# A change to a kernel

A Trainium2 kernel in raw Bass. Each change is traced through the code before it is run; then its result is given, and at the end why.

## The inputs

The reference program's inputs, by name, type and shape:

~~~text
x: float32 [4, 256, 128]
ctx_1024: float32 [4, 256, 128]
mask_1x1xSxS2_ik0: int32 [1, 1, 256, 256]
mask_BxS2_bk0: bool [4, 256]
L0_xattn_w_q: float32 [128, 128]
L0_xattn_b_q: float32 [128]
L0_xattn_w_k: float32 [128, 128]
L0_xattn_b_k: float32 [128]
L0_xattn_w_v: float32 [128, 128]
L0_xattn_b_v: float32 [128]
L0_xattn_w_o: float32 [128, 128]
L0_xattn_b_o: float32 [128]
L0_ffn_classifier_weight: float32 [40, 128]
L0_ffn_e_score_correction_bias: float32 [40]
L0_ffn_gate_up_proj: float32 [40, 128, 128]
L0_ffn_down_proj: float32 [32, 128, 64]
L1_xattn_Wq: float32 [128, 128]
L1_xattn_bq: float32 [128]
L1_xattn_Wk: float32 [128, 128]
L1_xattn_bk: float32 [128]
L1_xattn_Wo: float32 [128, 128]
L1_xattn_bo: float32 [128]
L1_ffn_scale: float32 [128]
L1_ffn_centroids: float32 [8, 128]
L1_ffn_up_w: float32 [8, 128, 512]
L1_ffn_down_w: float32 [8, 256, 128]
~~~

## The kernel

This version passes the check below. Parts that the changes do not touch are left out, as marked.

~~~python
import math
from contextlib import ExitStack
import numpy as np
import concourse.bass as bass
from concourse import mybir
F32 = mybir.dt.float32
F32R = mybir.dt.float32r
BF16 = mybir.dt.bfloat16
I32 = mybir.dt.int32
U8 = mybir.dt.uint8
ALU = mybir.AluOpType
ACT = mybir.ActivationFunctionType
AX = mybir.AxisListType
P = 128
B, S, D = 4, 256, 128
T = B * S
TILES = T // P
QT = S // P
H0, DK = 16, 8
PAIRS = H0 // 2
# ... lines 21 to 25 left out
UNITS = 16
CHUNK = UNITS * P
GROUPS, GT = 2, 512
# ... lines 29 to 37 left out
DOWN_LAG = 3
N_DENSE = GROUPS * UNITS
LOW_ON_DVE = N_DENSE - 1
HID = CHUNK // E1
BLOCKS = GT // P + E1 - 1
ROW = 264
# ... lines 44 to 48 left out
for _name, _n in (("bq", 1), ("bqr", 1), ("bk", 1), ("bkr", 1), ("wq", D), ("wqr", D), ("wk", D), ("wkr", D),
                  ("wv", D), ("wo", D), ("wq1", D), ("wk1", D), ("wo1", D), ("cls", E_ALL), ("cent", E1),
                  ("bq1", 1), ("bk1", 1), ("scale", 1)):
# ... lines 52 to 57 left out
def misc_uses():
    uses = []
    for s in range(SLOTS):
        uses += [t for t in slot_tasks(s) if t[0] in MISC_READER]
    for n in range(2 * N_DENSE):
# ... lines 63 to 87 stand in the diff
        return [("kproj", 0), ("xT", 0), ("qproj", 0), ("kproj", 1), ("xT", 1), ("qproj", 1), ("vproj", 0)]
    if s == PAIRS - 1:
        tasks.append(("vproj", 1))
    for b in range(B):
        for name, at in PREP.items():
            if b > 1 and s == PAIRS * (b - 2) + at:
# ... lines 94 to 98 left out
def tail_tasks(s, b):
    return [(name, b) for name, at in TAIL.items() if s == PAIRS * b + B_START + PAIRS + 1 + at]
def unit_tasks(n, late):
# ... lines 102 to 110 stand in the diff
    uses = misc_uses()
    k = uses.index(task)
    return sum(1 for t in uses[:k + 1] if MISC_READER[t[0]] == MISC_READER[task[0]])
def build(nc, x, ctx_t, ctx_tok, mask_q, mask_k, pad, small, rows, experts, ident, rope, sel, sort, fill, out):
    with ExitStack() as ctx:
        def sb(name, shape, dt=F32):
            return ctx.enter_context(nc.sbuf_tensor(name, shape, dt))
        def sem(name):
            return ctx.enter_context(nc.semaphore(name))
        psum = ctx.enter_context(nc.psum_tensor("psum", [P, 8, 512], F32))
        row_blocks = [nc.dram_tensor(f"row_blocks{g}", [BLOCKS * P, ROW], F32, kind="Internal").ap() for g in range(GROUPS)]
# ... lines 122 to 136 left out
        ropet = sb("ropet", [P, 4, S])
# ... lines 138 to 143 left out
        late = sb("late", [P, 4096])
# ... lines 145 to 148 left out
        xnT = sb("xnT", [P, 2, S])
        early = sb("early", [P, 6144])
# ... lines 151 to 180 left out
        cls32 = xnT
        wT = sb("wT", [P, T], BF16)
        ws0 = sb("ws0", [P, 3, 2, CHUNK], F32R)
        we = big[:, :].rearrange("p (h n) -> p h n", h=2)
        xs = sb("xs", [P, 2, T], F32R)
# ... lines 186 to 195 stand in the diff
        pT1 = [[halves[1][:, a, :].rearrange("p (k q) -> p k q", k=QT) for a in range(2)],
               [ctxn[:, :, :, :].rearrange("p a t d -> p (a t d)").rearrange("p (k q) -> p k q", k=QT), ctxnT[:, :, :]]]
        nm1 = sb("nm1", [P, 2, QT])
        sum1 = sb("sum1", [P, 2, QT])
        row_tok = late[:, 0:4 * ROW].rearrange("p (t c) -> p t c", c=ROW)
        sortc = sb("sortc", [P, SORT_COLS])
        row_blk = [t.rearrange("p (j c) -> p j c", c=ROW) for t in (
            early[:, 2560:2560 + BLOCKS * ROW],
            late[:, 4 * ROW:4 * ROW + BLOCKS * ROW])]
# ... lines 205 to 207 left out
        place_i = sb("place_i", [P, GROUPS, 4], I32)
        token_i = sb("token_i", [P, GROUPS, BLOCKS], I32)
        weight_i = sb("weight_i", [P, GROUPS, BLOCKS], I32)
# ... lines 211 to 223 left out
        so_le = so[:, 160:160 + BLOCKS * E1].rearrange("p (j e) -> p j e", e=E1)
        so_n, so_first, so_end = so[:, 248:256], so[:, 256:264], so[:, 264:272]
        so_expert = so[:, 276:276 + BLOCKS]
        in_x, in_x1, in_xrest, in_ctx0, in_ctx, in_qkw, in_small, in_ident, in_rope, in_ropek, in_mask, in_rows, in_pad, in_late = (
            sem(n) for n in ("in_x", "in_x1", "in_xrest", "in_ctx0", "in_ctx", "in_qkw", "in_small", "in_ident", "in_rope", "in_ropek",
                             "in_mask", "in_rows", "in_pad", "in_late"))
        ones_rows = sem("ones_rows")
        in_raw = [sem(f"in_raw{i}") for i in range(12)]
        scratch_k = [sem(f"scratch_k{b}") for b in range(B)]
        scratch_q = [sem(f"scratch_q{b}") for b in range(B)]
        stack_in = [sem(f"stack_in{b}") for b in range(B)]
        maxrow_in = [sem(f"maxrow_in{b}") for b in range(B)]
        out_done = sem("out_done")
        in_sort, filled, rows_out, out_rows = (sem(n) for n in ("in_sort", "filled", "rows_out", "out_rows"))
        blocks_in = [[sem(f"blocks_in{g}{c}") for c in range(2)] for g in range(GROUPS)]
        place_ready, weight_ready, token_ready = (sem(n) for n in ("place_ready", "weight_ready", "token_ready"))
        blk_u, blk_h, blk_y, blk_xhi, blk_silu, blk_hid, blk_hhi, blk_hlo, blk_out = (
            sem(n) for n in ("blk_u", "blk_h", "blk_y", "blk_xhi", "blk_silu", "blk_hid", "blk_hhi", "blk_hlo", "blk_out"))
        dve_self, pool_self, act_self = sem("dve_self"), sem("pool_self"), sem("act_self")
        misc_full, misc_dve, misc_act = sem("misc_full"), sem("misc_dve"), sem("misc_act")
        consts_ready, masks_ready, norm_stats, normed = (sem(n) for n in ("consts_ready", "masks_ready", "norm_stats", "normed"))
        maxes_read = sem("maxes_read")
        hidden_ready, up_read, nm1_ready, dve_consts, qk_ready, routed, x4_ready = (
            sem(n) for n in ("hidden_ready", "up_read", "nm1_ready", "dve_consts", "qk_ready",
                             "routed", "x4_ready"))
        last_lo_ready, csum_done = sem("last_lo_ready"), sem("csum_done")
        rw_ready, skip_normed, rms_ready, shift_ready = (
            sem(n) for n in ("rw_ready", "skip_normed", "rms_ready", "shift_ready"))
        rstd_ready, qks_ready, pool_consts, wsplit, lo_ready, acc4_ready = (
            sem(n) for n in ("rstd_ready", "qks_ready", "pool_consts", "wsplit", "lo_ready", "acc4_ready"))
        exps_done, pv_evicted, act_exp_rt, silu_ready, hi_ready, y_evicted, whi_ready, xsq_done, qhi_ready = (
            sem(n) for n in ("exps_done", "pv_evicted", "act_exp_rt", "silu_ready", "hi_ready", "y_evicted",
                             "whi_ready", "xsq_done", "qhi_ready"))
        notfull_done, scores_max, scores_exp, pv_done, gates_done, wb_done, y_done = (
            sem(n) for n in ("notfull_done", "scores_max", "scores_exp", "pv_done", "gates_done", "wb_done", "y_done"))
# ... lines 259 to 264 left out
        def small_w(name):
            return sm[:, SM[name][0]:SM[name][1]]
# ... lines 267 to 291 left out
        def _(sp):
# ... lines 293 to 296 left out
            sp.dma_start(id32[:, :], ident).then_inc(in_ident, 16)
            sp.dma_start(sm[:, 0:SMALL_QK], small[:, 0:SMALL_QK]).then_inc(in_qkw, 16)
            sp.dma_start(ctxT[:, 0:S], ctx_t[:, 0:S]).then_inc(in_ctx0, 16)
            sp.dma_start(ropet[:, 2:4, :], rope[:, 2:4, :]).then_inc(in_ropek, 16)
            sp.dma_start(maskq_i[:, 0, :, :], mask_q).then_inc(in_mask, 16)
            sp.dma_start(maskq_i[:, 1, :, :], mask_k).then_inc(in_mask, 16)
            sp.dma_start(ropet[:, 0:2, :], rope[:, 0:2, :]).then_inc(in_rope, 16)
            x_batches(1, 2, in_x1)
            sp.dma_start(ctxT[:, S:T], ctx_t[:, S:T]).then_inc(in_ctx, 16)
            sp.dma_start(sm[:, SMALL_QK:SMALL], small[:, SMALL_QK:SMALL]).then_inc(in_small, 16)
            sp.dma_start(rowb[:, :], rows.to_broadcast([P, ROWS])).then_inc(in_rows, 16)
            def late_loads():
                x_batches(2, B, in_xrest)
                sp.dma_start(sg[:, :, :], sel[:, 0:1024]).then_inc(in_late, 16)
                sp.dma_start(h32[:, :, :], sel[:, 1024:2048]).then_inc(in_late, 16)
                sp.dma_start(pad8, pad.to_broadcast([P, T])).then_inc(in_pad, 16)
                sp.dma_start(ctxk[:, :, :], ctx_tok.rearrange("(t p) d -> p t d", p=P)).then_inc(in_late, 16)
            def stack_batch(b):
# ... lines 315 to 320 left out
                def read_both(t, r, first):
                    src = qk_scratch[b, r, t].rearrange("l (d j) q -> (l d) (j q)", j=PAIRS)
                    sp.dma_start(rows_of(t, r, first), src).then_inc(stack_in[b], 16)
                def read_turned(r):
                    src = qk_scratch[b, r, 0].rearrange("l (d j) q -> l d (j q)", j=PAIRS)
                    for half in range(2):
                        sp.dma_start(rows_of(0, r, 16)[8 * half:8 * (half + 1), :], src[1 - half]).then_inc(stack_in[b], 16)
                sp.wait_ge(qks_ready, 2 * b + 1)
                write(1, scratch_k[b])
                sp.wait_ge(scratch_k[b], 32)
                if b >= 3:
                    sp.wait_ge(scores_exp, PAIRS * (b - 2))
                read_both(1, 0, 0)
                sp.wait_ge(qks_ready, 2 * b + 2)
# ... lines 335 to 338 left out
                sp.wait_ge(scratch_q[b], 32)
# ... lines 340 to 342 left out
            def maxrow_batch(b):
                sp.wait_ge(misc_dve, misc_reads(("maxT", b)))
                for r in range(2):
                    sp.dma_start(stacks[64 * r + 32:64 * r + 33, 0, b % 3, :, :].bitcast(F32),
# ... lines 347 to 352 left out
                            late_loads()
                    if name == "maxT":
                        maxrow_batch(b)
# ... lines 356 to 362 stand in the diff
                sp.dma_start(row_blk[g][:, 0:4, :], blocks_of[:, 0:4, :]).then_inc(blocks_in[g][0], 16)
                sp.dma_start(row_blk[g][:, 4:BLOCKS, :], blocks_of[:, 4:BLOCKS, :]).then_inc(blocks_in[g][1], 16)
        @block.gpsimd
        def _(pool):
# ... lines 367 to 380 left out
            def inv_sqrt(n, at):
                pool.wait_ge(norm_stats, n + 1)
                then(nc.gpsimd.tensor_scalar_add(veps[:, at, :], mv[:, at, :, 1], LN_EPS))
                nc.gpsimd.tensor_tensor(rstd[:, at, :], veps[:, at, :], half[:, 0, :], ALU.pow).then_inc(rstd_ready, 1)
# ... lines 385 to 436 left out
            def late_task(name, b):
                if name == "oproj":
                    inv_sqrt(ln_index(1, b), ln_index(1, b) % 2)
                if name in ("part0", "part1", "part2"):
                    split_routing(b, int(name[-1]))
                if name == "yT":
                    inv_sqrt_group(ln_index(2, b))
                if name == "oproj1":
                    rms_factor(b)
                if name == "skip":
                    inv_sqrt_group(ln_index(3, b))
                    skip_shift(b)
                if name == "rank":
                    pool.wait_ge(skip_normed, 2 * (b + 1))
                    if b == 0:
                        pool.wait_ge(wsplit, 24)
                    else:
# ... lines 454 to 467 stand in the diff
                        late_task(name, b)
                if n < LOW_ON_DVE:
                    pool.wait_ge(hi_ready, n + 1)
                    nc.gpsimd.tensor_tensor(hs(n)[:, 1, :], h32[:, n % 2, :], hs(n)[:, 0, :].bitcast(F32),
                                            ALU.subtract).then_inc(lo_ready, 1)
# ... lines 473 to 488 stand in the diff
            def unpack_selectors():
                act.wait_ge(in_late, 48)
                nc.scalar.copy(seln[:, 0:8, :], sg[:, :, :].rearrange("p a (b n) -> p (a b) n", n=P))
# ... lines 492 to 509 left out
            def evict(task, dst, src, bias=None):
                act.wait_ge(misc_full, misc_index(task) + 1)
                if bias is None:
                    nc.scalar.copy(dst, src).then_inc(misc_act, 1)
                else:
                    nc.scalar.activation(dst, src, ACT.Identity, bias=bias).then_inc(misc_act, 1)
            def misc_task(name, b):
                task = (name, b)
                m = misc_bank(task) if name in MISC_READER else None
                if name == "xT":
                    evict(task, xnT[:, b % 2, :], m[:, 0:S])
# ... lines 521 to 526 left out
                elif name == "ctxT":
                    evict(task, ctxnT[:, b % 2, :], m[:, 0:S])
                elif name == "logits":
                    act.wait_ge(misc_dve, misc_reads(task))
                    for t in range(QT):
                        last = nc.scalar.activation(rt_e[:, t, :], rt_s[:, t, :], ACT.Exp,
# ... lines 533 to 539 stand in the diff
                    evict(task, q1T[b][:, :, :].rearrange("p b q -> p (b q)"), m, small_w("bq1"))
                elif name in ("s1", "s1_"):
                    k = int(name == "s1_")
                    act.wait_ge(nm1_ready, 2 * b + k + 1)
                    for t in range(QT):
# ... lines 545 to 552 stand in the diff
                    act.wait_ge(shift_ready, b + 1)
                    a = int(name != "dist")
                    for t in range(QT):
# ... lines 556 to 558 left out
                elif name == "xT4":
                    act.wait_ge(misc_dve, misc_reads(task))
                    nc.scalar.activation(xsq[:, :, :], cls32[:, :, :], ACT.Square).then_inc(xsq_done, 1)
                elif name in ("xb0", "xb1", "xb2"):
                    c = int(name[-1])
                    n_cols = P * (min(4 * c + 4, BLOCKS) - 4 * c)
                    act.wait_ge(misc_full, misc_index(task) + 1)
                    if b == 1:
                        act.wait_ge(blk_u, BLOCKS)
                    nc.scalar.activation(xbT[c][:, 0, 0:n_cols], m[:, 0:n_cols], ACT.Identity,
                                         scale=small_w("scale")).then_inc(blk_xhi, 1)
# ... lines 570 to 602 left out
            for n in range(N_DENSE):
                act.wait_ge(gates_done, n + 1)
# ... lines 605 to 612 left out
                if n == UNITS + DOWN_LAG - 1:
                    act.wait_ge(y_done, UNITS)
                    nc.scalar.copy(yT[:, :], psum[:, 5, :]).then_inc(y_evicted, 1)
                for late in range(2):
                    for name, b in unit_tasks(n, late):
                        misc_task(name, b)
            hidden_high(N_DENSE - 1)
            act.wait_ge(y_done, N_DENSE)
            act.wait_ge(misc_full, misc_index(("yT", 0)) + 1)
            nc.scalar.copy(yT[:, :], psum[:, 5, :]).then_inc(y_evicted, 1)
# ... lines 623 to 629 stand in the diff
                        act.wait_ge(blk_u, n + 1)
                        if n >= 2:
                            act.wait_ge(blk_hid, n - 1)
                        nc.scalar.activation(sg[:, n % 2, 0:HID], psum[:, n % 2, 0:HID], ACT.Silu).then_inc(blk_silu, 1)
                    if 1 <= i <= BLOCKS:
                        n = BLOCKS * g + i - 1
# ... lines 636 to 642 stand in the diff
            own = [0]
            def then(ins):
                own[0] += 1
                ins.then_inc(dve_self, 1)
                dve.wait_ge(dve_self, own[0])
            def norm_begin(at, src):
                for t in range(QT):
                    last = nc.vector.bn_stats(stats[:, at, t, :], src[:, t, :])
                then(last)
                for t in range(QT):
                    last = nc.vector.bn_aggr(mv[:, at, t, :], stats[:, at, t, :])
# ... lines 654 to 702 left out
            def misc_task(name, b):
# ... lines 704 to 709 left out
                if name in ("qproj", "kproj"):
# ... lines 711 to 713 left out
                    nc.vector.scalar_tensor_tensor(rot[:, b % 2, t, 1, :], m[:, S:2 * S], small_w(names[1]),
                                                   ropet[:, 2 * t + 1, :], ALU.add,
                                                   ALU.mult).then_inc(misc_dve, 1)
                    dve.wait_ge(misc_dve, misc_reads(task))
# ... lines 718 to 725 left out
                elif name == "vproj":
# ... lines 727 to 732 left out
                    last.then_inc(misc_dve, 1)
# ... lines 734 to 736 left out
                elif name == "maxT":
                    nc.vector.tensor_copy(maxrow[:, b % 2, :], m[0:16, 0:S]).then_inc(misc_dve, 1)
                    dve.wait_ge(misc_dve, misc_reads(task))
                elif name in ("ctx0", "ctx1"):
# ... lines 741 to 743 left out
                    nc.vector.tensor_tensor(ctxn[:, b % 2, t, :].rearrange("p (h d) -> p h d", d=DK), v[:, :, 0:DK],
                                            rden[:, t, :].unsqueeze(2).to_broadcast([P, H0, DK]),
                                            ALU.mult).then_inc(misc_dve, 1)
                elif name == "oproj":
                    then(nc.vector.tensor_tensor(x_in[:, 2 * b:2 * b + 2, :], x_in[:, 2 * b:2 * b + 2, :],
                                                 rowb[:, ROW_BO:ROW_BO + D].unsqueeze(1).to_broadcast([P, QT, D]), ALU.add))
                    nc.vector.tensor_tensor(xres[:, b % 2, :, :], x_in[:, 2 * b:2 * b + 2, :],
                                            m[:, 0:QT * D].rearrange("p (t d) -> p t d", t=QT), ALU.add).then_inc(misc_dve, 1)
                    dve.wait_ge(misc_dve, misc_reads(task))
# ... lines 753 to 755 left out
                elif name == "xT2":
# ... lines 757 to 759 left out
                    nc.vector.tensor_tensor(xs[:, 1, cols], m[:, 0:S], xs[:, 0, cols].bitcast(F32),
                                            ALU.subtract).then_inc(misc_dve, 1)
                elif name == "logits":
                    then(nc.vector.tensor_copy(rt_s[:, :, :], m[:, 0:64 * QT].rearrange("p (t e) -> p t e", t=QT)[:, :, 0:E_ALL]))
                    nc.vector.tensor_reduce(rt_neg[:, :], m[:, 0:64 * QT].rearrange("p (t e) -> p t e", t=QT)[:, :, 0:E_ALL],
                                            AX.X, ALU.max, negate=True).then_inc(misc_dve, 1)
                    dve.wait_ge(misc_dve, misc_reads(task))
# ... lines 767 to 794 left out
                elif name == "wT":
                    if b == 0:
                        dve.wait_ge(pool_consts, 1)
                    nc.vector.tensor_copy(wT[0:W_PARTS * E_ROUTED, S * b:S * (b + 1)], m[0:W_PARTS * E_ROUTED, 0:S]).then_inc(misc_dve, 1)
                elif name == "yT":
                    nc.vector.tensor_tensor(acc[:, 4 * b:4 * b + 4, :], acc[:, 4 * b:4 * b + 4, :],
                                            m.rearrange("p (t d) -> p t d", t=4), ALU.add).then_inc(misc_dve, 1)
                    dve.wait_ge(misc_dve, misc_reads(task))
                    norm_begin_group(lambda t: acc[:, 4 * b + t, :])
                elif name == "norm2":
# ... lines 805 to 810 left out
                    if b == 0:
                        dve.wait_ge(in_sort, 16)
                        nc.vector.tensor_copy(before16[:, :], sortc[:, 0:P])
                    dve.wait_ge(normed, 2 * B + b + 1)
                    nc.vector.tensor_tensor(acc[:, 4 * b:4 * b + 4, :], acc[:, 4 * b:4 * b + 4, :],
                                            rowb[:, ROW_BO1:ROW_BO1 + D].unsqueeze(1).to_broadcast([P, 4, D]),
                                            ALU.add).then_inc(dve_self, 1)
                    own[0] += 1
# ... lines 819 to 824 stand in the diff
                    then(nc.vector.reciprocal(sum1[:, :, :], sum1[:, :, :]))
                    for t in range(4):
                        last = nc.vector.scalar_tensor_tensor(
                            xres[:, t // 2, t % 2, :], m[:, D * t:D * (t + 1)], sum1[:, t // 2, t % 2:t % 2 + 1],
                            acc[:, 4 * b + t, :], ALU.mult, ALU.add)
                    last.then_inc(misc_dve, 1)
                    dve.wait_ge(misc_dve, misc_reads(task))
                    norm_begin_group(lambda t: xres[:, t // 2, t % 2, :])
                elif name == "norm3":
# ... lines 834 to 836 left out
                    else:
                        dve.wait_ge(rows_out, 64)
# ... lines 839 to 844 left out
                elif name == "xT4":
                    x32 = cls32[:, :, :].rearrange("p a q -> p (a q)")
                    nc.vector.tensor_scalar(x32, m, small_w("scale"), None, ALU.mult).then_inc(misc_dve, 1)
                elif name in ("xb0", "xb1", "xb2"):
# ... lines 849 to 851 left out
                    nc.vector.scalar_tensor_tensor(xbT[c][:, 1, 0:n_cols], m[:, 0:n_cols], small_w("scale"),
                                                   xbT[c][:, 0, 0:n_cols].bitcast(F32), ALU.mult,
                                                   ALU.subtract).then_inc(misc_dve, 1)
                elif name == "dist":
# ... lines 856 to 865 left out
                    last.then_inc(misc_dve, 1)
                elif name == "rank":
# ... lines 868 to 875 left out
                    nc.vector.scalar_tensor_tensor(so_pos, so_first.unsqueeze(1).to_broadcast([P, 4, E1]), float(P), before,
                                                   ALU.mult, ALU.add).then_inc(misc_dve, 1)
                    dve.wait_ge(misc_dve, misc_reads(task))
                    then(nc.vector.tensor_tensor(so_mine, so_pos, oh16[:, 0:4, :], ALU.mult))
                    nc.vector.tensor_reduce(place_i[:, b, :], so_mine, AX.X, ALU.max).then_inc(place_ready, 1)
# ... lines 881 to 922 left out
            for n in range(N_DENSE):
# ... lines 924 to 932 left out
                for late in range(2):
                    for name, b in unit_tasks(n, late):
# ... lines 935 to 937 left out
                    nc.vector.tensor_tensor(hs(n)[:, 1, :], h32[:, n % 2, :], hs(n)[:, 0, :].bitcast(F32),
                                            ALU.subtract).then_inc(last_lo_ready, 1)
            dve.wait_ge(lo_ready, LOW_ON_DVE)
# ... lines 941 to 947 stand in the diff
                        dve.wait_ge(blk_silu, n + 1)
                        if n >= 2:
                            dve.wait_ge(blk_h, n - 1)
                        nc.vector.tensor_tensor(h32[:, n % 2, 0:HID], sg[:, n % 2, 0:HID], psum[:, n % 2, HID:2 * HID],
                                                ALU.mult).then_inc(blk_hid, 1)
                    if 1 <= i <= BLOCKS:
                        n = BLOCKS * g + i - 1
# ... lines 955 to 961 stand in the diff
                        dve.wait_ge(blocks_in[g][1], 16)
                        nc.vector.tensor_copy(token_i[:, g, :], row_blk[g][:, :, 2 * D]).then_inc(token_ready, 1)
                    if i >= 2:
                        n, j = BLOCKS * g + i - 2, i - 2
                        dve.wait_ge(blk_y, n + 1)
                        y = psum[:, 5 - n % 2, 0:2 * D]
                        then(nc.vector.tensor_tensor(row_blk[g][:, j, D:2 * D], row_blk[g][:, j, D:2 * D], y[:, D:2 * D], ALU.add))
                        nc.vector.tensor_tensor(row_blk[g][:, j, D:2 * D], row_blk[g][:, j, D:2 * D], y[:, 0:D],
                                                ALU.add).then_inc(blk_out, 1)
        @block.tensor
        def _(pe):
            uses = misc_uses()
            def claim(task):
                k = uses.index(task)
                if k >= 2:
                    prev = uses[k - 2]
                    pe.wait_ge(misc_dve if MISC_READER[prev[0]] == "dve" else misc_act, misc_reads(prev))
                return misc_bank(task)
            def mm(o, w, r, start=True, stop=True):
                return nc.tensor.matmul(o, w, r, start=start, stop=stop, skip_group_check=True)
            def split3(o, wh, wl, xh, xl, start, stop):
                mm(o, wh, xh, start, False)
                mm(o, wh, xl, False, False)
                return mm(o, wl, xh, False, stop)
            def misc_task(name, b):
# ... lines 987 to 999 left out
                elif name == "qproj":
                    pe.wait_ge(misc_act, misc_reads(("xT", b)))
# ... lines 1002 to 1021 left out
                elif name == "ctxT":
                    pe.wait_ge(misc_dve, misc_reads(("ctx1", b)))
                    for t in range(QT):
                        last = nc.tensor.transpose(m[:, P * t:P * (t + 1)], ctxn[:, b % 2, t, :], id32[:, :])
                elif name == "oproj":
                    pe.wait_ge(misc_act, misc_reads(("ctxT", b)))
# ... lines 1028 to 1034 left out
                elif name == "logits":
                    pe.wait_ge(misc_dve, misc_reads(("xT2", b)))
                    for t in range(QT):
                        last = mm(m[:, 64 * t:64 * t + E_ALL], cls32[:, b % 2, P * t:P * (t + 1)], small_w("cls"))
# ... lines 1039 to 1042 left out
                elif name == "yT":
                    pe.wait_ge(y_evicted, b + 1)
                    for t in range(4):
                        last = nc.tensor.transpose(m[:, P * t:P * (t + 1)], yT[:, P * t:P * (t + 1)], id32[:, :])
                elif name == "xT3":
# ... lines 1048 to 1050 left out
                elif name == "q1":
                    pe.wait_ge(misc_act, misc_reads(("xT3", b)))
                    last = mm(m, small_w("wq1"), xT3[b][:, :, :].rearrange("p b q -> p (b q)"))
                elif name in ("s1", "s1_"):
                    k = int(name == "s1_")
                    pe.wait_ge(misc_act, misc_reads(("q1", b)))
# ... lines 1057 to 1063 stand in the diff
                    for k in range(QT):
                        for t in range(QT):
# ... lines 1066 to 1072 stand in the diff
                            last = mm(m[:, S * a:S * (a + 1)], ctxk[:, QT * (2 * b + a) + k, :], pT1[b][a][:, k, :],
                                      k == 0, k == QT - 1)
                elif name == "oproj1":
                    pe.wait_ge(misc_act, misc_reads(("pv1", b)))
                    for t in range(4):
                        last = mm(m[:, D * t:D * (t + 1)], q1T[b][:, t // 2, P * (t % 2):P * (t % 2 + 1)], small_w("wo1"))
                elif name == "xT4":
# ... lines 1080 to 1082 left out
                elif name in ("xb0", "xb1", "xb2"):
                    c = int(name[-1])
                    pe.wait_ge(blocks_in[b][min(c, 1)], 16)
                    for j in range(4 * c, min(4 * c + 4, BLOCKS)):
                        last = nc.tensor.transpose(m[:, P * (j - 4 * c):P * (j - 4 * c + 1)], row_blk[b][:, j, 0:D], id32[:, :])
                elif name == "rank":
                    pe.wait_ge(misc_dve, misc_reads(("dist", b)))
                    last = mm(m[:, 0:5 * E1], before16[:, :], oh16[:, :, :].rearrange("p t e -> p (t e)"), True, False)
                    for t in range(4):
                        last = mm(m[:, E1 * (t + 1):5 * E1], all16[:, :], oh16[:, t, :].unsqueeze(1).to_broadcast([P, 4 - t, E1]),
                                  False, t == 3)
                elif name == "dist":
# ... lines 1095 to 1110 left out
            for s in range(SLOTS):
# ... lines 1112 to 1150 left out
                if t >= 1 and t % 2 == 0:
# ... lines 1152 to 1154 left out
                    if quad % QUADS == 0:
                        pe.wait_ge(misc_dve, misc_reads(("vproj", pb)))
# ... lines 1157 to 1169 left out
                if s == PAIRS + 2:
                    pe.wait_ge(consts_ready, 1)
                    mm(psum[:, BANK_NOTFULL, 0:E1], ones[:, :], c2[:, 1, :]).then_inc(csum_done, 1)
            def down(n):
                g, u = n // UNITS, n % UNITS
                pe.wait_ge(hi_ready, n + 1)
                if n < LOW_ON_DVE:
                    pe.wait_ge(lo_ready, n + 1)
                else:
                    pe.wait_ge(last_lo_ready, n - LOW_ON_DVE + 1)
                if u == 0 and n > 0:
                    pe.wait_ge(y_evicted, g)
                if n == 0:
                    pe.wait_ge(pv_evicted, 2 * B)
                cols = slice(P * u, P * (u + 1))
                split3(psum[:, 5, :], ws0[:, 2, 0, cols], ws0[:, 2, 1, cols], hs(n)[:, 0, :], hs(n)[:, 1, :],
                       u == 0, u == UNITS - 1).then_inc(y_done, 1)
            for n in range(N_DENSE):
                g, u = n // UNITS, n % UNITS
                toks = slice(GT * g, GT * (g + 1))
                if u == 0:
                    pe.wait_ge(misc_dve, misc_reads(("xT2", 2 * g + 1)))
# ... lines 1192 to 1200 left out
                split3(psum[:, 2 + n % 2, :], up[:, 0, :], up[:, 1, :], xs[:, 0, toks], xs[:, 1, toks],
                       True, True).then_inc(gates_done, 1)
                for task in unit_tasks(n, 0):
                    misc_task(*task)
                if n >= DOWN_LAG:
                    down(n - DOWN_LAG)
                if u == 0:
                    pe.wait_ge(misc_dve, misc_reads(("wT", 2 * g + 1)))
                    if n == 0:
                        pe.wait_ge(pv_evicted, 2 * B - 1)
                if n >= 1:
                    pe.wait_ge(hidden_ready, n)
# ... lines 1213 to 1220 stand in the diff
                    weight_i[0:1, g, :], engines=(mybir.EngineType.PE,), min_val=0, max_val=(E1 - 1) * EXPERT_W,
                    skip_runtime_bounds_check_because="clamped to the last expert where it is stored")[1]
            def block_up(g, j, at):
                n = BLOCKS * g + j
                pe.wait_ge(misc_dve, misc_reads((f"xb{j // 4}", g)))
                if n == 0:
                    pe.wait_ge(hidden_ready, N_DENSE)
# ... lines 1228 to 1230 left out
                wh, wl = (we[:, l, bass.ds(at, UP_W)] for l in range(2))
                xh, xl = (xbT[j // 4][:, l, P * (j % 4):P * (j % 4 + 1)] for l in range(2))
                mm(psum[:, n % 2, :], xh, wh, True, False)
                mm(psum[:, n % 2, :], xh, wl, False, False)
                mm(psum[:, n % 2, :], xl, wh, False, True).then_inc(blk_u, 1)
# ... lines 1236 to 1242 left out
            def block_down(n, at):
                pe.wait_ge(blk_hlo, n + 1)
                if n == 0:
                    pe.wait_ge(y_evicted, GROUPS)
                if n >= 2:
                    pe.wait_ge(blk_out, n - 1)
                y = psum[:, 5 - n % 2, :]
                w = we[:, :, UP_W:][:, :, bass.ds(at, DOWN_W)]
                for k in range(2):
# ... lines 1252 to 1269 stand in the diff
def rope_tables():
    inv = (1.0 / 10000.0 ** (np.arange(0, DK, 2, dtype=np.float32) / DK)).astype(np.float32)
    f = np.arange(S, dtype=np.float32)[None, :] * np.concatenate([inv, inv])[:, None]
    cos, sin = np.cos(f), np.sin(f)
    sign = np.array([-1.0] * (DK // 2) + [1.0] * (DK // 2), np.float32)[:, None]
    one = np.stack([cos / math.sqrt(DK), sign * sin / math.sqrt(DK), cos, sign * sin], axis=1)
    return np.tile(np.repeat(one, PAIRS, axis=0), (2, 1, 1)).astype(np.float32)
SORT_FULL, SORT_LESS, SORT_BLOCK = P, P + 32, P + 96
SORT_TOKEN = SORT_BLOCK + BLOCKS * E1
SORT_COLS = SORT_TOKEN + 4
def sort_tables():
    m = np.zeros((P, SORT_COLS), np.float32)
    m[:, 0:P] = np.triu(np.ones((P, P)), 1)
    m[:, SORT_FULL:SORT_FULL + 32] = np.tile(P * np.arange(4), E1)
    m[:, SORT_LESS:SORT_LESS + 64] = np.tril(np.ones((E1, E1)), -1).reshape(-1)
    m[:, SORT_BLOCK:SORT_BLOCK + BLOCKS * E1] = np.repeat(np.arange(BLOCKS), E1)
    m[:, SORT_TOKEN:] = P * np.arange(4)[None, :] + np.arange(P)[:, None]
    return m
def selectors():
    m = np.zeros((P, UNITS, P), np.float32)
    for u in range(UNITS):
# ... lines 1291 to 1294 left out
def kernel(x, ctx_1024, mask_1x1xSxS2_ik0, mask_BxS2_bk0, L0_xattn_w_q, L0_xattn_b_q, L0_xattn_w_k, L0_xattn_b_k,
# ... lines 1296 to 1303 left out
    heads = DK * np.arange(H0).reshape(PAIRS, 2).T
    plain = (heads[:, None, :] + np.arange(DK)[None, :, None]).reshape(-1)
    turned = (heads[:, None, :] + swap[None, :, None]).reshape(-1)
    wq, wk, bq, bk = a(L0_xattn_w_q), a(L0_xattn_w_k), a(L0_xattn_b_q), a(L0_xattn_b_k)
    small = np.concatenate([
        bq[plain][:, None], bq[turned][:, None], bk[plain][:, None], bk[turned][:, None], wq[plain].T, wq[turned].T,
        wk[plain].T, wk[turned].T, a(L0_xattn_w_v).T, a(L0_xattn_w_o).T, a(L1_xattn_Wq).T, a(L1_xattn_Wk).T,
        a(L1_xattn_Wo).T, a(L0_ffn_classifier_weight).T, a(L1_ffn_centroids).T, a(L1_xattn_bq)[:, None],
        a(L1_xattn_bk)[:, None], a(L1_ffn_scale)[:, None]], axis=1)
    rows = np.concatenate([a(L0_xattn_b_v), a(L0_xattn_b_o), a(L1_xattn_bo), a(L0_ffn_e_score_correction_bias)])[None]
    gu = a(L0_ffn_gate_up_proj)[:E_ROUTED].reshape(E_ROUTED, 2, 64, D)
    up1 = a(L1_ffn_up_w).reshape(E1, D, 2, CHUNK // E1)
    experts = np.stack([
        gu[:, 0].transpose(2, 0, 1).reshape(D, CHUNK),
        gu[:, 1].transpose(2, 0, 1).reshape(D, CHUNK),
        a(L0_ffn_down_proj).transpose(0, 2, 1).reshape(UNITS, P, D).transpose(1, 0, 2).reshape(P, CHUNK),
        *np.concatenate([up1[:, :, ::-1].transpose(1, 0, 2, 3).reshape(D, E1, UP_W),
                         a(L1_ffn_down_w).reshape(E1, 2, P, D).transpose(2, 0, 1, 3).reshape(P, E1, DOWN_W)],
                        axis=2).reshape(P, 3, CHUNK).transpose(1, 0, 2)], axis=1)
    mask = a(mask_1x1xSxS2_ik0)[0, 0]
    arrays = {
        "x": a(x).reshape(T, D), "ctx_t": a(ctx_1024).reshape(T, D).T, "ctx_tok": a(ctx_1024).reshape(T, D),
# ... lines 1326 to 1332 stand in the diff
    out = nc.dram_tensor("out", (T, D), F32, kind="ExternalOutput").ap()
    build(nc, *aps, out)
    result = run(nc, [arrays], core_ids=[0])
    return result.results[0]["out"].reshape(B, S, D)
~~~

## The check

Each version is built for the chip and then run in the instruction-level simulator with its race detector on. The run must end, and the outputs must be finite and agree with the reference within bounds. A version can fail by a data race, a semaphore race, a deadlock, NaN or inf, wrong values, a read of memory that it has not written, or a refusal by the build. The simulator fills memory that was never written with NaN and refuses most reads of bytes that still belong to an earlier tile.

## Change 1, to the kernel above

~~~diff
--- before.py
+++ after.py
@@ -63,25 +63,27 @@
         uses += [t for t in unit_tasks(n // 2, n % 2) if t[0] in MISC_READER]
     for g in range(GROUPS):
         for at in range(2 * (BLOCKS + 2)):
-            uses += [t for t in block_tasks(g, at) if t[0] in MISC_READER]
+            uses += [t for t in block_tasks(g, "pe", at) if t[0] in MISC_READER]
     return uses
 MISC_READER = {
     "xT": "act", "qproj": "dve", "kproj": "dve", "vproj": "dve", "maxT": "dve", "ctx0": "dve",
     "ctx1": "dve", "ctxT": "act", "oproj": "dve", "xT2": "dve", "logits": "dve", "wT": "dve", "yT": "dve",
-    "k1proj": "act", "xT3": "act", "q1": "act", "s1": "act", "s1_": "act", "pT": "act", "pT_": "act", "pv1": "act",
+    "k1proj": "act", "xT3": "act", "q1": "act", "s1": "act", "s1_": "act", "pT": "act", "pT_": "dve", "pv1": "act",
     "oproj1": "dve", "xT4": "dve", "dist": "dve", "rank": "dve",
     "xb0": "dve", "xb1": "dve", "xb2": "dve",
 }
 PREP = {"norm0": 8, "kproj": 9, "xT": 9, "qproj": 10, "vproj": 12}
 TAIL = {"ctx0": 0, "ctx1": 0, "ctxT": 1, "oproj": 2, "norm": 4, "xT2": 5, "logits": 6, "route": 7, "route1": 8,
         "route2": 9, "part0": 9, "part1": 10, "part2": 11, "wT": 13}
-SECOND = {"yT": 6, "k1proj": 7, "norm2": 7, "xT3": 9, "q1": 10, "s1": 11, "s1_": 11, "pT": 13, "pT_": 13, "pv1": 14,
-          "oproj1": 16, "norm3": 17, "skip": 18, "xT4": 19, "dist": 21, "rank": 24, "rows0": 27, "rows1": 28, "rows2": 29,
-          "rows3": 30}
-BESIDE_BLOCKS = ({"yT": 0, "norm2": 0, "xb0": 0, "k1proj": 0, "xT3": 0, "q1": 1, "s1": 1, "s1_": 1, "xb1": 3, "pT": 3,
-                  "pT_": 3, "pv1": 4, "oproj1": 4, "norm3": 5, "xb2": 5, "skip": 6, "xT4": 7, "dist": 7, "rank": 9, "rows0": 9,
-                  "rows1": 9, "rows2": 9, "rows3": 9},
-                 {"xb0": 0, "xb1": 1, "xb2": 3})
+SECOND = {"yT": 7, "norm2": 9, "xT3": 11, "q1": 13, "s1": 15, "s1_": 15, "pT": 17, "pT_": 17, "pv1": 19, "oproj1": 21,
+          "norm3": 23, "skip": 24, "xT4": 25, "dist": 27, "rank": 29}
+KEYS_AT = (5, 6)
+ENGINES = ("pe", "act", "dve", "pool")
+BESIDE_BLOCKS = ({"yT": (0, 0, 0, 0), "norm2": (0, 0, 0, 0), "xT3": (0, 0, 0, 0), "q1": (0, 0, 0, 0), "xb0": (0, 0, 0, 0),
+                  "s1": (0, 0, 0, 0), "s1_": (0, 0, 0, 0), "pT": (1, 0, 0, 0), "pT_": (2, 0, 0, 0), "pv1": (2, 1, 1, 1),
+                  "oproj1": (3, 3, 1, 1), "xb1": (3, 3, 3, 3), "norm3": (3, 3, 3, 3), "skip": (4, 4, 4, 4), "xT4": (8, 8, 8, 8),
+                  "dist": (10, 10, 10, 10), "rank": (12, 12, 12, 12), "xb2": (13, 13, 13, 13), "rows": (12, 12, 12, 12)},
+                 {"xb0": (0, 0, 0, 0), "xb1": (1, 1, 1, 1), "xb2": (3, 3, 3, 3)})
 def slot_tasks(s):
     tasks = []
     if s == 0:
@@ -102,9 +104,11 @@
     g, u = n // UNITS, n % UNITS
     if g == 0:
         return [task for b in range(B) for task in tail_tasks(SLOTS + u, b)] if late else []
-    return [(name, 0) for name, at in SECOND.items() if at == 2 * u + late]
-def block_tasks(g, at):
-    return [(name, g if name.startswith("xb") else 1) for name, when in BESIDE_BLOCKS[g].items() if when == at]
+    return [("k1proj", b) for b in range(GROUPS) if KEYS_AT[b] == 2 * u + late] + [
+        (name, 0) for name, at in SECOND.items() if at == 2 * u + late]
+def block_tasks(g, engine, at):
+    k = ENGINES.index(engine)
+    return [(name, g if name.startswith("xb") else 1) for name, when in BESIDE_BLOCKS[g].items() if when[k] == at]
 def misc_index(task):
     return misc_uses().index(task)
 def misc_reads(task):
@@ -186,10 +190,10 @@
         sg = early[:, 0:1024].rearrange("p (n t) -> p n t", n=2)
         h32 = early[:, 1024:2048].rearrange("p (n t) -> p n t", n=2)
         yT = early[:, 2048:2560]
-        k1T = ropet[:, 0:2, :]
+        k1T = [ropet[:, 0:2, :], ropet[:, 2:4, :]]
         halves = [t.rearrange("p (n t) -> p n t", n=2) for t in (early[:, 3584:4608], early[:, 4608:5632])]
         xT3 = [t.rearrange("p (n q) -> p n q", n=2) for t in (early[:, 2560:3072], wT[:, :].bitcast(F32))]
-        q1T = [early[:, 3072:3584].rearrange("p (n q) -> p n q", n=2), ropet[:, 2:4, :]]
+        q1T = [early[:, 3072:3584].rearrange("p (n q) -> p n q", n=2), xnT]
         sm1 = [[halves[0][:, a, :].rearrange("p (t k) -> p t k", t=QT) for a in range(2)],
                [maskb[:, :, :, :].rearrange("p a t k -> p (a t k)").bitcast(F32).rearrange("p (t k) -> p t k", t=QT),
                 x_in[:, 0:4, :].rearrange("p t d -> p (t d)").rearrange("p (t k) -> p t k", t=QT)]]
@@ -356,7 +360,10 @@
             sp.dma_start(sortc[:, :], sort).then_inc(in_sort, 16)
             sp.wait_ge(exps_done, A_SLOTS)
             for g in range(GROUPS):
-                sp.dma_start(row_blocks[g], fill.to_broadcast([BLOCKS * P, ROW])).then_inc(filled, 16)
+                for j in range(BLOCKS):
+                    sp.wait_ge(gates_done, UNITS * g + j + 1)
+                    sp.dma_start(row_blocks[g][P * j:P * (j + 1), :].rearrange("(a r) c -> a (r c)", a=16),
+                                 fill.rearrange("(a r) c -> a (r c)", a=16)).then_inc(filled, 16)
             for g in range(GROUPS):
                 sp.wait_ge(rows_out, 64 * (g + 1))
                 blocks_of = row_blocks[g].rearrange("(j p) c -> p j c", p=P)
@@ -454,14 +461,20 @@
                         pool.wait_ge(rows_out, 64)
                     nc.gpsimd.tensor_tensor(row_tok[:, :, D:2 * D], xres[:, :, :, :].rearrange("p a t d -> p (a t) d"),
                                             xn[:, :, :, :].rearrange("p a t d -> p (a t) d"), ALU.add).then_inc(acc4_ready, 1)
-                if name.startswith("rows"):
-                    t = int(name[-1])
-                    if t == 0:
-                        pool.wait_ge(filled, 16 * GROUPS)
-                        pool.wait_ge(acc4_ready, b + 1)
-                        pool.wait_ge(place_ready, b + 1)
-                    nc.gpsimd.indirect_dma_start(row_blocks[b], bass.IndirectOffsetOnAxis(ap=place_i[:, b, t:t + 1], axis=0),
+            def rows_to_blocks(g):
+                pool.wait_ge(filled, 16 * BLOCKS * (g + 1))
+                pool.wait_ge(acc4_ready, g + 1)
+                pool.wait_ge(place_ready, g + 1)
+                for t in range(4):
+                    nc.gpsimd.indirect_dma_start(row_blocks[g], bass.IndirectOffsetOnAxis(ap=place_i[:, g, t:t + 1], axis=0),
                                                  row_tok[:, t, :], None).then_inc(rows_out, 16)
+            def block_out(g, j):
+                if j == 0:
+                    pool.wait_ge(token_ready, g + 1)
+                pool.wait_ge(blk_out, BLOCKS * g + j + 1)
+                nc.gpsimd.indirect_dma_start(out, bass.IndirectOffsetOnAxis(ap=token_i[:, g, j:j + 1], axis=0),
+                                             row_blk[g][:, j, D:2 * D], None, bounds_check=T - 1,
+                                             oob_is_err=False).then_inc(out_rows, 16)
             for n in range(N_DENSE):
                 for late in range(2):
                     for name, b in unit_tasks(n, late):
@@ -473,16 +486,19 @@
                     if wi < 24 and n % 2 == 1:
                         split_weights(wi)
                         wi += 1
+            rows_to_blocks(0)
             for at in range(2 * (BLOCKS + 2)):
-                for name, b in block_tasks(0, at):
-                    late_task(name, b)
-            for g in range(GROUPS):
-                pool.wait_ge(token_ready, g + 1)
-                for j in range(BLOCKS):
-                    pool.wait_ge(blk_out, BLOCKS * g + j + 1)
-                    nc.gpsimd.indirect_dma_start(out, bass.IndirectOffsetOnAxis(ap=token_i[:, g, j:j + 1], axis=0),
-                                                 row_blk[g][:, j, D:2 * D], None, bounds_check=T - 1,
-                                                 oob_is_err=False).then_inc(out_rows, 16)
+                for name, b in block_tasks(0, "pool", at):
+                    if name == "rows":
+                        rows_to_blocks(1)
+                    else:
+                        late_task(name, b)
+                if at >= 7 and at % 2 == 1 and (at - 7) // 2 < BLOCKS:
+                    block_out(0, (at - 7) // 2)
+            for j in range(BLOCKS - 2, BLOCKS):
+                block_out(0, j)
+            for j in range(BLOCKS):
+                block_out(1, j)
             pool.wait_ge(out_rows, 16 * GROUPS * BLOCKS)
         @block.scalar
         def _(act):
@@ -533,7 +549,7 @@
                                                     bias=rt_neg[:, t:t + 1], accum_out=rt_sum[:, t:t + 1])
                     last.then_inc(act_exp_rt, 1)
                 elif name == "k1proj":
-                    evict(task, k1T[:, :, :].rearrange("p b k -> p (b k)"), m, small_w("bk1"))
+                    evict(task, k1T[b].rearrange("p b k -> p (b k)"), m, small_w("bk1"))
                 elif name == "xT3":
                     evict(task, xT3[b][:, :, :].rearrange("p b q -> p (b q)"), m)
                 elif name == "q1":
@@ -545,8 +561,8 @@
                         last = nc.scalar.activation(sm1[b][k][:, t, :], m[:, S * t:S * (t + 1)], ACT.Exp,
                                                     bias=nm1[:, k, t:t + 1], accum_out=sum1[:, k, t:t + 1])
                     last.then_inc(misc_act, 1)
-                elif name in ("pT", "pT_"):
-                    evict(task, pT1[b][int(name == "pT_")], m.rearrange("p (k q) -> p k q", k=QT))
+                elif name == "pT":
+                    evict(task, pT1[b][0], m.rearrange("p (k q) -> p k q", k=QT))
                 elif name == "pv1":
                     evict(task, q1T[b][:, :, :].rearrange("p b q -> p (b q)"), m)
                 elif name in ("dist", "rank"):
@@ -623,7 +639,7 @@
             act.wait_ge(hidden_ready, N_DENSE)
             for g in range(GROUPS):
                 for i in range(BLOCKS + 2):
-                    for name, b in block_tasks(g, 2 * i):
+                    for name, b in block_tasks(g, "act", 2 * i):
                         misc_task(name, b)
                     if i < BLOCKS:
                         n = BLOCKS * g + i
@@ -636,7 +652,7 @@
                         act.wait_ge(blk_h, n + 1)
                         nc.scalar.copy(hbT[:, n % 2, 0, :, :], psum[:, 2 + n % 2, 0:HID].rearrange("p (k q) -> p k q", k=2)
                                        ).then_inc(blk_hhi, 1)
-                    for name, b in block_tasks(g, 2 * i + 1):
+                    for name, b in block_tasks(g, "act", 2 * i + 1):
                         misc_task(name, b)
         @block.vector
         def _(dve):
@@ -819,6 +835,8 @@
                 elif name in ("s1", "s1_"):
                     nc.vector.tensor_reduce(nm1[:, int(name == "s1_"), :], m.rearrange("p (t k) -> p t k", t=QT), AX.X,
                                             ALU.max, negate=True).then_inc(nm1_ready, 1)
+                elif name == "pT_":
+                    nc.vector.tensor_copy(pT1[b][1], m.rearrange("p (k q) -> p k q", k=QT)).then_inc(misc_dve, 1)
                 elif name == "oproj1":
                     dve.wait_ge(misc_act, misc_reads(("pv1", b)))
                     dve.wait_ge(dve_self, own[0])
@@ -941,7 +959,7 @@
             dve.wait_ge(y_done, N_DENSE)
             for g in range(GROUPS):
                 for i in range(BLOCKS + 2):
-                    for name, b in block_tasks(g, 2 * i):
+                    for name, b in block_tasks(g, "dve", 2 * i):
                         misc_task(name, b)
                     if i < BLOCKS:
                         n = BLOCKS * g + i
@@ -955,7 +973,7 @@
                         dve.wait_ge(blk_hhi, n + 1)
                         nc.vector.tensor_tensor(hbT[:, n % 2, 1, :, :], psum[:, 2 + n % 2, 0:HID].rearrange("p (k q) -> p k q", k=2),
                                                 hbT[:, n % 2, 0, :, :].bitcast(F32), ALU.subtract).then_inc(blk_hlo, 1)
-                    for name, b in block_tasks(g, 2 * i + 1):
+                    for name, b in block_tasks(g, "dve", 2 * i + 1):
                         misc_task(name, b)
                     if i == 2:
                         dve.wait_ge(blocks_in[g][0], 16)
@@ -1057,7 +1075,7 @@
                     pe.wait_ge(consts_ready, 1)
                     mm(m, ones16, padneg[0:1, 2 * b + k, :].unsqueeze(1).to_broadcast([1, QT, S]), True, False)
                     for t in range(QT):
-                        last = mm(m[:, S * t:S * (t + 1)], q1T[b][:, k, P * t:P * (t + 1)], k1T[:, k, :], False, t == QT - 1)
+                        last = mm(m[:, S * t:S * (t + 1)], q1T[b][:, k, P * t:P * (t + 1)], k1T[b][:, k, :], False, t == QT - 1)
                 elif name in ("pT", "pT_"):
                     a = int(name == "pT_")
                     pe.wait_ge(misc_act, misc_reads(("s1_" if a else "s1", b)))
@@ -1066,7 +1084,8 @@
                             last = nc.tensor.transpose(m[:, S * k + P * t:S * k + P * (t + 1)],
                                                        sm1[b][a][:, t, P * k:P * (k + 1)], id32[:, :])
                 elif name == "pv1":
-                    pe.wait_ge(misc_act, misc_reads(("pT_", b)))
+                    pe.wait_ge(misc_act, misc_reads(("pT", b)))
+                    pe.wait_ge(misc_dve, misc_reads(("pT_", b)))
                     pe.wait_ge(in_late, 48)
                     for a in range(2):
                         for k in range(QT):
@@ -1213,8 +1232,6 @@
                 mm(psum[:, 4, :], seln[:, u, :], wT[:, toks]).then_inc(wb_done, 1)
                 for task in unit_tasks(n, 1):
                     misc_task(*task)
-            for n in range(N_DENSE - DOWN_LAG, N_DENSE):
-                down(n)
             def weights_of(g):
                 pe.wait_ge(weight_ready, g + 1)
                 return nc.values_load_multi_w_load_instructions(
@@ -1252,18 +1269,21 @@
                     mm(y[:, 0:2 * D], hbT[:, n % 2, 0, k, :], w[:, :, D * k:D * (k + 1)], k == 0, False)
                     last = mm(y[:, 0:D], hbT[:, n % 2, 1, k, :], w[:, 0, D * k:D * (k + 1)], False, k == 1)
                 last.then_inc(blk_y, 1)
+            for n in range(N_DENSE - DOWN_LAG, N_DENSE - 1):
+                down(n)
+            weight_at = weights_of(0)
+            down(N_DENSE - 1)
             for g in range(GROUPS):
-                weight_at = None
+                if g == 1:
+                    weight_at = weights_of(1)
                 for i in range(BLOCKS + 2):
-                    for task in block_tasks(g, 2 * i):
+                    for task in block_tasks(g, "pe", 2 * i):
                         misc_task(*task)
-                    if i == 0:
-                        weight_at = weights_of(g)
                     if i < BLOCKS:
                         block_up(g, i, weight_at[i])
                     if 1 <= i <= BLOCKS:
                         hidden_turned(BLOCKS * g + i - 1)
-                    for task in block_tasks(g, 2 * i + 1):
+                    for task in block_tasks(g, "pe", 2 * i + 1):
                         misc_task(*task)
                     if i >= 2:
                         block_down(BLOCKS * g + i - 2, weight_at[i - 2])
@@ -1326,7 +1346,7 @@
         "mask_q": mask.reshape(QT, P, S).transpose(1, 0, 2), "mask_k": mask.T.reshape(QT, P, S).transpose(1, 0, 2),
         "pad": a(mask_BxS2_bk0).reshape(1, T), "small": small, "rows": rows, "experts": experts,
         "ident": np.eye(P, dtype=np.float32), "rope": rope_tables(), "sel": selectors(),
-        "sort": sort_tables(), "fill": np.where(np.arange(ROW) == 2 * D, 4.0 * T, 0.0).astype(np.float32)[None]}
+        "sort": sort_tables(), "fill": np.tile(np.where(np.arange(ROW) == 2 * D, 4.0 * T, 0.0).astype(np.float32), (P, 1))}
     arrays = {k: np.ascontiguousarray(v) for k, v in arrays.items()}
     nc = bacc.Bacc("TRN2", target_bir_lowering=False, num_devices=1)
     aps = [nc.dram_tensor(k, v.shape, mybir.dt.from_np(v.dtype), kind="ExternalInput").ap() for k, v in arrays.items()]
~~~

### Trace

1. The diff, in its order:
- `misc_uses`: block tasks are now taken in PE order.
- `MISC_READER`: `pT_` moves from act to dve.
- `SECOND`, `KEYS_AT`, `BESIDE_BLOCKS`: new times, per engine in the last.
- `unit_tasks`, `block_tasks`: two `k1proj` tasks, and an engine argument.
- `k1T` becomes two buffers in `ropet`; `q1T[1]` becomes `xnT`.
- SP: 22 fill DMAs instead of 2, paced by `gates_done`, all on `filled`.
- Pool: `rows_to_blocks(g)` waits `filled >= 16 * BLOCKS * (g + 1)`; `block_out` is interleaved, on `out_rows`.
- ACT: `k1proj` per batch, and `pT` only.
- DVE: new copy for `pT_` on `misc_dve`.
- PE: `k1T[b]`, a double wait in `pv1`, `weights_of(0)` before the last `down`.
- Host: `fill` is now [128, 264].

2. Constants. `so_n` starts at 248 and `so_le` at 160 with BLOCKS*E1 columns; 88 = 11 * 8, so E1 = 8 and BLOCKS = 4 + 7 = 11. HID = 256. UNITS = 16, N_DENSE = 32.

3. Do the per-engine orders agree with the PE order? PE for g=0: at 0 yT, xT3, q1, xb0, s1, s1_; at 1 pT; at 2 pT_, pv1; at 3 oproj1, xb1; then xT4 (8), dist (10), rank (12), xb2 (13). The ACT readers run as xT3, q1, s1, s1_, pT (all at 0), pv1 (at 1): the same order. The DVE readers run as yT, xb0, pT_ (at 0), oproj1 (at 1), xb1 (3), xT4, dist, rank, xb2: the same order. The `misc_reads` counts therefore match.

4. Does the earlier placement on ACT and DVE deadlock? DVE at 0 waits for PE's pT_ (at 2). Before it PE runs `block_up(0)`, needing `xb0`, which DVE has already done, and pT, whose claim needs s1. Then pv1 waits for ACT's pT and DVE's pT_; both engines reach them. DVE then does product 0 (`blk_silu` 1 from ACT, which comes after ACT's pT) and waits in oproj1. PE reaches oproj1 after `block_up(1)` and `hidden_turned(0)`; the latter's printed producer is `blk_hid` 1, already issued. ACT's pv1 follows silu 0. oproj1 claims the bank of pT_, already read. This closes with no printed cycle. The inner waits of norm3 and `hidden_turned` are left out.

5. `q1T[1] = xnT` is also `cls32`. Is the last reader of `cls32` for batch 0 done? PE's `dist` (27) precedes PE's q1(1), and ACT writes only after `misc_full` for q1(1). ACT's own square reads earlier; the rank and block tasks lie between. Later, xT4(1) writes `cls32` on DVE after `misc_full` of xT4, which follows oproj1's reads on PE. This closes on `act.wait_ge(misc_full, misc_index(task) + 1)` in `evict`, and on the matching full wait before the DVE read as far as it is printed.

6. `k1T[1]` in `ropet[:, 2:4, :]`: its last reads are the rope products of kproj on DVE, in the attention slots. PE's later claims wait `misc_dve` past those tasks before k1proj is issued, and ACT waits `misc_full`. No longer shared with `q1T[1]`, so this closes.

7. `pT_` on DVE: `tensor_copy` of a PSUM bank into fp32 SBUF is legal. PE's reader waits `misc_dve, misc_reads(("pT_", b))`. This closes.

8. Does oproj1(1) on DVE overwrite `xres` while Pool still reads it for `acc4_ready` of batch 0? DVE reads xb0 first; PE produced that after `blocks_in[0]`, which SP issues after `rows_out` 64, which Pool issues after `acc4_ready` 1. Ordered.

9. `weights_of(0)` before `down(31)`: it needs `weight_ready` 1. PE's rank(0) is at 29, unit 14 late (n = 30), already behind. The DVE line that increments is left out, but nothing printed makes it wait for `down(31)`.

10. The fills. SP, g = 0: j = 0 waits `gates_done` 1, j = 5 waits 6, j = 10 waits 11. g = 1: j = 0 waits 17, j = 10 waits 27. Each issues a DMA with `.then_inc(filled, 16)`. The total is 352. No wait on `filled` stands on SP between the groups. DRAM shapes agree: 128 rows of 264 viewed as 16 runs of 8 * 264 on both sides.

11. Which increments can meet Pool's `pool.wait_ge(filled, 16 * BLOCKS * (g + 1))` at g = 0, value 176? `rows_to_blocks(0)` stands after Pool's whole unit loop, whose `hi_ready` wait reaches 31. By then `gates_done` has reached at least 27, so all 22 fills may be in flight. Suppose ten fills of group 0 land (160), the eleventh is late, and the first of group 1 lands: 176 is met. Pool then scatters rows into a block that the late fill can still overwrite.

12. Does being on one SP queue close this? The Trainium skill's page on DMA says completion is not FIFO per issuing engine, and that two in-flight DMAs sharing one semaphore let a later one's engine completions fill an earlier one's count; it asks for one semaphore per in-flight slot. The `gates_done` pacing orders a group 1 issue after matmuls, not after the group 0 landing. The former wait was for 32 out of 32, the full total, so it had no such ambiguity. Elsewhere some partial groups have their own semaphores: `blocks_in[g][0]` and `blocks_in[g][1]`, `scratch_k[b]`. This one does not close: several sets of increments meet the wait.

13. Pool's output loop. `at` runs 0 to 25. `if at >= 7 and at % 2 == 1 and (at - 7) // 2 < BLOCKS`: at 7 gives j = 0, 15 gives 4, 23 gives 8, 25 gives 9. So the loop covers j = 0..9. Then `for j in range(BLOCKS - 2, BLOCKS)` issues 9 and 10. Block 9 of group 0 is scattered twice.

14. Effect of the repeat: 12 + 11 = 23 scatters, 368 increments, while the last wait is `16 * GROUPS * BLOCKS` = 352. That wait can be met with one scatter still outstanding, again by different sets. The two scatters of block 9 write identical bytes, so values stay right; they also write the same rows of `out` with no order. Unordered scatters into `out` over computed rows existed in the passing code.

15. Pool ordering around at 12: rank(1) waits `rows_out` 64, rows waits `place_ready` 2 from DVE's rank at 12; DVE needs nothing of Pool's block_out up to there in the printed lines. `rows_out` stays clean: group 1's rows follow Pool's own wait for 64.

16. Weighing. The shared `filled` count is met first, at `rows_to_blocks(0)`, and stands on every schedule as a wait below the total of unordered increments. The `out_rows` wait of 352 against 368 is a second fault of the same kind at the end. The data race behind the first (late fill against scatter) is a consequence. The forecast is a semaphore race on `filled`.

Verdict before the run: it fails with a semaphore race (chance of passing: 12 in 100).

### Result

The version failed with a semaphore race.

~~~text
SemaphoreRace: Pool (I-474) waits for semaphore $145 filled >= 176, which can be met by SP (I-157) (incremented it to 16), SP (I-159) (incremented it to 32), SP (I-161) (incremented it to 48), SP (I-163) (incremented it to 64), SP (I-165) (incremented it to 80), SP (I-167) (incremented it to 96), SP (I-169) (incremented it to 112), SP (I-171) (incremented it to 128), SP (I-173) (incremented it to 144), SP (I-175) (incremented it to 160), SP (I-177) (incremented it to 176) and also by SP (I-179) (incremented it to 192), SP (I-181) (incremented it to 208), SP (I-183) (incremented it to 224), SP (I-185) (incremented it to 240), SP (I-187) (incremented it to 256), SP (I-189) (incremented it to 272), SP (I-191) (incremented it to 288), SP (I-193) (incremented it to 304), SP (I-195) (incremented it to 320), SP (I-197) (incremented it to 336), SP (I-199) (incremented it to 352): on hardware the
~~~

## Trying a fix

Steps 11 and 12 found this: Pool I-474 waits for `filled` >= 176 while SP I-179 to I-199 also increment it; the message is cut. Each group needs its own count. Steps 13 and 14 found the same slip in `out_rows`: block 9 is scattered twice, 368 against 352.

~~~diff
--- before.py
+++ after.py
@@ -239,5 +239,6 @@
         maxrow_in = [sem(f"maxrow_in{b}") for b in range(B)]
         out_done = sem("out_done")
-        in_sort, filled, rows_out, out_rows = (sem(n) for n in ("in_sort", "filled", "rows_out", "out_rows"))
+        in_sort, rows_out, out_rows = (sem(n) for n in ("in_sort", "rows_out", "out_rows"))
+        filled = [sem(f"filled{g}") for g in range(GROUPS)]
         blocks_in = [[sem(f"blocks_in{g}{c}") for c in range(2)] for g in range(GROUPS)]
         place_ready, weight_ready, token_ready = (sem(n) for n in ("place_ready", "weight_ready", "token_ready"))
@@ -364,5 +365,5 @@
                     sp.wait_ge(gates_done, UNITS * g + j + 1)
                     sp.dma_start(row_blocks[g][P * j:P * (j + 1), :].rearrange("(a r) c -> a (r c)", a=16),
-                                 fill.rearrange("(a r) c -> a (r c)", a=16)).then_inc(filled, 16)
+                                 fill.rearrange("(a r) c -> a (r c)", a=16)).then_inc(filled[g], 16)
             for g in range(GROUPS):
                 sp.wait_ge(rows_out, 64 * (g + 1))
@@ -463,5 +464,5 @@
                                             xn[:, :, :, :].rearrange("p a t d -> p (a t) d"), ALU.add).then_inc(acc4_ready, 1)
             def rows_to_blocks(g):
-                pool.wait_ge(filled, 16 * BLOCKS * (g + 1))
+                pool.wait_ge(filled[g], 16 * BLOCKS)
                 pool.wait_ge(acc4_ready, g + 1)
                 pool.wait_ge(place_ready, g + 1)
@@ -496,5 +497,5 @@
                 if at >= 7 and at % 2 == 1 and (at - 7) // 2 < BLOCKS:
                     block_out(0, (at - 7) // 2)
-            for j in range(BLOCKS - 2, BLOCKS):
+            for j in range(BLOCKS - 1, BLOCKS):
                 block_out(0, j)
             for j in range(BLOCKS):
~~~

Each `filled[g]` receives 11 increments of 16, and Pool waits for the full 176, so no other set can meet the wait. The output loop now issues blocks 0 to 9 and then 10, giving 22 scatters and exactly 352. One more semaphore is used. The main risk is a fault hidden so far, in the reuse of `xnT` or `ropet` or in the new engine orders, whose inner waits are partly left out. Chance of passing: 74 in 100.

The patched version passed the check.

The run confirms that the patched version builds and passes the simulator check; it was not run on a chip. The patch cures the fault with a full count per group and adds no wait, so the paced fills and the interleaved output stay. The `range(BLOCKS - 1, BLOCKS)` hunk was not run alone, so its need rests on the count of 23 scatters.

## Why change 1 failed

A wait below the total of unordered increments can be met by the wrong set of them. The message applies this rule to `filled`, and the Trainium skill's DMA page gives the ground: completion is not FIFO per issuing engine. Before the change, 2 fills and a wait for `16 * GROUPS` = 32, the full total, protected these lines.

On a chip a scatter could start early, and a late fill of group 0 could overwrite scattered rows and give wrong values. That is not run.

The trace in hindsight. The forecast was right. Steps 11 and 12 decided it, and both hold.

Recounted: BLOCKS is 11; the last fill of group 1 waits for `gates_done` 27; Pool has passed `hi_ready` 31 before `rows_to_blocks(0)`. The doubled block 9 in steps 13 and 14 is real by the arithmetic, and the message does not mention it. In the patched version the loops leave 22 scatters.

Steps 4, 5, 6 and 9 rested partly on left-out lines. The pass of the patched version supports their orders in the simulator only.

To carry over. When one DMA per group becomes many and a wait for all becomes a wait per group, check whether the increments of later groups on the same semaphore are ordered after the wait, or after the increments that the wait counts. If they are ordered after neither, add such an order, or give each group its own semaphore and wait for its full count. When a loop is split into an interleaved part and a remainder, count the increments of both parts against the final wait.
